# A change to a kernel

A Trainium2 kernel in raw Bass. Each change is traced through the code before it is run; then its result is given, and at the end why.

## The inputs

From the reference program:

~~~python
kernel_name = 'mk_xattn_ffn_d1_seqx_r8_2634f3'
~~~

The reference program's inputs, by name, type and shape:

~~~text
x: float32 [32, 56, 256]
ctx_2048: float32 [32, 1500, 256]
mask_BxS2_bf1: bool [32, 1500]
L0_xattn_Wq: float32 [256, 256]
L0_xattn_Wk: float32 [256, 64]
L0_xattn_Wv: float32 [256, 64]
L0_xattn_Wo: float32 [256, 256]
L0_ffn_gate_w: float32 [256, 32]
L0_ffn_wg: float32 [32, 256, 96]
L0_ffn_wu: float32 [32, 256, 96]
L0_ffn_wd: float32 [32, 96, 256]
L0_ffn_sg: float32 [256, 192]
L0_ffn_su: float32 [256, 192]
L0_ffn_sd: float32 [192, 256]
~~~

## The kernel

This version passes the check below. Parts that the changes do not touch are left out, as marked.

~~~python
from contextlib import ExitStack
import numpy as np
import concourse.bass as bass
from concourse import mybir
F32 = mybir.dt.float32
BF16 = mybir.dt.bfloat16
U8 = mybir.dt.uint8
F32R = mybir.dt.float32r
ALU = mybir.AluOpType
ACT = mybir.ActivationFunctionType
AX_X = mybir.AxisListType.X
B, NQ, D = 32, 56, 256
NK = 1500
G, J, DH = 4, 4, 16
H = G * J
T = B * NQ
NT = T // 128
BLK = 448
NBLK = T // BLK
E, TOPK, FE, FS = 32, 6, 96, 192
HID = E * FE + FS
NH = -(-HID // 128)
HP = NH * 128
EPS = 1e-5
THIRD = [(0, 512), (512, 512), (1024, NK - 1024)]
CHUNK = [(c, min(128, NK - c)) for c in range(0, NK, 128)]
NC = len(CHUNK)
QH = H * NQ
TQ = 2 * NQ
NU = 3 * 2 * G
# ... lines 31 to 51 left out
    last = sum(cost[w[0]] for w in work) - UNITS_END
    order, done, n = [], 0, 0
# ... lines 54 to 63 left out
UNITS_BEGIN, UNITS_END, UNITS_BURST = 80, 330, 2
KV_STEPS = (2, 6, 10)
ORDER = batch_order()
QBANDS = [0, 0, 0, 1, 1, 2]
NBAND = len(QBANDS)
BANDS = NBAND * DH
EXTRA = BANDS
MASKROW = EXTRA + 12
ROWS = MASKROW + 1
MASKED = -2.0 ** 100
VSTEPS = [1, 2, 4]
UP = list(range(16, 32)) * 2
CREDIT = 2
def _dram_in(nc, name, shape, dt):
    return nc.dram_tensor(name, shape, dt, kind="ExternalInput").ap()
def build(nc, x_nat, x_tr, ctx_tr, mask, w_q, w_kv, w_o, gate_w, w_moe, c_ident, c_identb, c_krows,
          c_qrows, c_sel, out_tr):
    ctx = ExitStack()
    with ctx:
        def sb(name, shape, dt, scope=ctx):
            return scope.enter_context(nc.sbuf_tensor(name, shape, dt))
        def sem(name):
            return ctx.enter_context(nc.semaphore(name))
        ident = sb("ident", [128, 128], F32)
        identb = sb("identb", [128, 128], BF16)
        wq = sb("wq", [128, 2, D], F32)
        wkv = sb("wkv", [128, 2, 128], F32)
        wo = sb("wo", [128, J, D], F32)
        gate = sb("gate", [128, 2, E], F32)
        resid = sb("resid", [128, 2, T], F32)
        attn = sb("attn", [128, J, T], F32)
        stats = sb("stats", [128, NT, 6], F32)
        mv = sb("mv", [128, NT, 2], F32)
        var = sb("var", [128, NT], F32)
        std = sb("std", [128, NT], F32)
        rstd = sb("rstd", [128, NT], F32)
        newt = sb("newt", [128, NT], F32)
        warm = sb("warm", [1, 2], F32)
        att = ExitStack()
        qst = sb("qst", [ROWS, H, T], BF16, att)
# ... lines 104 to 123 left out
        xnat = attn_flat[:, 0:NT * D].rearrange("p (n d) -> p n d", d=D)
        xnT = attn_flat[:, NT * D:NT * D + 2 * T].rearrange("p (h t) -> p h t", h=2)
# ... lines 126 to 128 left out
        att.close()
        wmoe = sb("wmoe", [128, NH, 6, 128], F32)
        assert NH * 6 * 128 * 4 <= H * T * 2 + 2 * 2 * NK * 4
        x1nat, x2T = xnat, xnT
        score = sb("score", [128, NT, E + 2], F32)
        top8 = sb("top8", [128, NT, 8], F32)
        rest = sb("rest", [128, NT, E + 2], F32)
        chosen = sb("chosen", [128, NT, E], F32)
        wsum = sb("wsum", [128, NT], F32)
        wrec = sb("wrec", [128, NT], F32)
        cres = sb("cres", [128, NT, E], F32)
        cparts = sb("cparts", [128, NT, 3 * E], BF16)
        combine = sb("combine", [3 * E + 1, T], BF16)
        sel = sb("sel", [3 * E + 1, HP], BF16)
        silu = [sb(f"silu{p}", [128, BLK], F32) for p in range(2)]
        gated = sb("gated", [128, BLK], F32)
        hid = sb("hid", [128, BLK], F32)
        x2p = [sb(f"x2p{a}", [128, 2, T], F32R) for a in range(2)]
        hidp = [[sb(f"hidp{p}{a}", [128, BLK], F32R) for a in range(2)] for p in range(2)]
        wgup = [[sb(f"wgup{p}{a}", [128, 4, 128], F32R) for a in range(2)] for p in range(2)]
        wdp = [[sb(f"wdp{p}{a}", [128, 2, 128], F32R) for a in range(2)] for p in range(2)]
        stp = [ctx.enter_context(nc.psum_tensor(f"stp{p}", [128, 2, 512], F32)) for p in range(2)]
        sbk = [ctx.enter_context(nc.psum_tensor(f"sbk{p}", [128, 512], F32)) for p in range(2)]
        obk = ctx.enter_context(nc.psum_tensor("obk", [128, 512], F32))
        misc = ctx.enter_context(nc.psum_tensor("misc", [128, 512], F32))
        sbkb = sbk[0][:, :].bitcast(BF16)
        qbank = [stp[0][:, 0, :], stp[0][:, 1, :], stp[1][:, 0, :], stp[1][:, 1, :]]
        k_parts = nc.dram_tensor("k_parts", (2, 3, DH * G, NK), BF16, kind="Internal").ap()
        q_parts = nc.dram_tensor("q_parts", (2, 128, 3, T), BF16, kind="Internal").ap()
        mask_bias = nc.dram_tensor("mask_bias", (B, NK), BF16, kind="Internal").ap()
# ... lines 159 to 168 left out
        vec = sem("vec")
        var_done = sem("var_done")
        std_done = sem("std_done")
        xn_done = sem("xn_done")
        xt_ready = sem("xt_ready")
        xt_done = sem("xt_done")
# ... lines 175 to 198 left out
        norm_step = sem("norm_step")
        y_ready = sem("y_ready")
        res_done = sem("res_done")
        x1t_ready = sem("x1t_ready")
        x1_done = sem("x1_done")
        lg_ready = sem("lg_ready")
        score_done = sem("score_done")
        cp_done = sem("cp_done")
        ct_ready = sem("ct_ready")
        ct_done = sem("ct_done")
        sel_in = sem("sel_in")
        NWP = 4
        WP = [(n * NH // NWP, (n + 1) * NH // NWP) for n in range(NWP)]
        w_in = [sem(f"w_in{n}") for n in range(NWP)]
        gu_ready = sem("gu_ready")
        x2_high = sem("x2_high")
        x2_cut = sem("x2_cut")
        gu_cut = [sem("gu_high"), sem("gu_low")]
        d_cut = [sem("d_high"), sem("d_low")]
        silu_done = sem("silu_done")
# ... lines 219 to 223 left out
        def first_batch(part):
            part(-2, -1, 0, kv=True)
        def over_batches(eng, part):
            part(-1, -1, 1, kv=True, turn=True)
            part(-1, -1, 1, nxt=True)
            part(0, 0, 0, now=True, nxt=True, turn=True, kv=True)
            part(1, 0, 1, now=True, nxt=True, turn=True, kv=True, end=True)
            with eng.Fori(1, B // 2 - 1) as i:
                for p in range(2):
                    part(2 * i + p, i, p, now=True, nxt=True, turn=True, kv=True, end=True)
            part(B - 2, B // 2 - 1, 0, now=True, nxt=True, turn=True, end=True)
            part(B - 1, B // 2 - 1, 1, now=True, end=True)
            part(B, B // 2, 0, end=True)
        def included(now, nxt, turn, kv, end):
            has = {"st": now, "pv": now, "u": nxt, "qb": nxt, "mx": nxt, "kv": kv, "last": end, "o": end}
            return [w for w in ORDER if (turn if w == ("vt", 2) else kv if w[0] == "vt" else has[w[0]])]
        def wait_weights(eng, k):
            for n, (a, _) in enumerate(WP):
                if k == a:
                    eng.wait_ge(w_in[n], 16)
        @block.sync
        def _(sync):
            def load_kvin(p):
                sync.dma_start(kvin[p][:, :, :], ctx_tr[p].rearrange("(h p) k -> p h k", p=128)) \
                    .then_inc(kvin_in[p], 16)
            sync.dma_start(maskin, mask).then_inc(mask_in, 16)
            sync.dma_start(xnat, x_nat.rearrange("(n p) d -> p n d", p=128)).then_inc(x_in, 16)
            sync.dma_start(ident[:, :], c_ident).then_inc(wkv_in, 16)
            sync.dma_start(wkv[:, :, :], w_kv.rearrange("(h p) n -> p h n", p=128)).then_inc(wkv_in, 16)
            load_kvin(0)
# ... lines 254 to 286 left out
            def row(a, r):
                return a[bass.ds(r, 1), :]
            def load_ctx(r, n):
                sync.wait_ge(kv_ready, 3 * (r - 1))
                src = ctx_tr[bass.ds(r, 1)].rearrange("o (h p) k -> p (o h) k", p=128)
                sync.dma_start(kvin[n][:, :, :], src).then_inc(kvin_in[n], 16)
# ... lines 293 to 317 left out
        def _(pe):
            def turn(src, n, banks, ready, before, base):
                pe.wait_ge(before, base + 2 * n + 2)
                if n >= 2:
                    pe.wait_ge(xt_done, base // 2 + n - 1)
                for a in range(2):
                    for h in range(2):
                        mm = pe.transpose(banks[n % 2][:, h * 256 + a * 128:h * 256 + a * 128 + 128],
                                          src[:, 2 * n + a, h * 128:h * 128 + 128], ident[:, :])
                mm.then_inc(ready, 1)
            def scores(b, p, c):
                k0, ks = CHUNK[c]
                if c == 0:
                    pe.wait_ge(qmax_done, b + 1)
                pe.wait_ge(exp_done, NC * b + c - 1 + CREDIT)
                for g in range(G):
                    mm = pe.matmul(stp[c % 2][0:ks, g // 2, (g % 2) * 224:(g % 2) * 224 + 224],
                                   kst[p][:, g, k0:k0 + ks], qb[p][:, g * 224:g * 224 + 224], start=True, stop=True)
                mm.then_inc(st_ready, 1)
# ... lines 337 to 359 left out
            def project(b, i, p, t, h):
                k0, ks = THIRD[t]
                if h == 0:
                    if not isinstance(b, int) or b or t:
                        pe.wait_ge(v_done, 4 * b + (VSTEPS[t - 1] if t else 0))
                    if t == 0:
                        pe.wait_ge(kvin_in[p], 16 * (i + 1))
                mm = pe.matmul(misc[:, 0:ks], wkv[:, h, :], kvin[p][:, h, k0:k0 + ks], start=(h == 0), stop=(h == 1))
                if h == 1:
                    mm.then_inc(kv_ready, 1)
            def turn_v(b, p, t):
                pe.wait_ge(kv_out, 2 * (3 * b + t) + 2)
                for a in range(4):
                    ks = CHUNK[4 * t + a][1]
                    mm = pe.transpose(misc[0:ks, a * 128:a * 128 + 128],
                                      kvf[(p + t) % 2][:, a * 128:a * 128 + ks], ident[:, :])
                mm.then_inc(vt_ready, 1)
            def turn_max(b):
                pe.wait_ge(nmax_step, 5 * (b + 1))
                for q in range(2 * G):
                    mm = pe.transpose(sbkb[EXTRA:EXTRA + 3, q * TQ:q * TQ + TQ], nparts[:, q, :],
                                      identb[0:TQ, 0:TQ])
                mm.then_inc(nmaxT_ready, 1)
# ... lines 383 to 402 left out
            for n in range(NT // 2):
                turn(xnat, n, sbk, xt_ready, xn_done, 0)
            pe.wait_ge(xt_done, NT // 2)
            pe.wait_ge(wq_in, 16)
            for m in range(2):
                for t in range(NBLK):
                    if m:
                        pe.wait_ge(q_out, 2 * (NBLK * (m - 1) + t + 1))
                    for h in range(2):
                        mm = pe.matmul(qbank[t][:, 0:BLK], wq[:, h, m * 128:m * 128 + 128],
                                       xnT[:, h, bass.ds(t * BLK, BLK)], start=(h == 0), stop=(h == 1))
                    mm.then_inc(q_ready, 1)
            pe.wait_ge(q_out, 4 * NBLK)
            pe.wait_ge(small_in, 48)
            pe.wait_ge(rows_in, 48)
            over_batches(pe, part)
            for t in range(NBLK):
                pe.wait_ge(norm_step, 4 * B)
                if t >= 2:
                    pe.wait_ge(res_done, t - 1)
                for h in range(2):
                    for j in range(J):
                        mm = pe.matmul(stp[t % 2][:, h, 0:BLK], wo[:, j, h * 128:h * 128 + 128],
                                       attn[:, j, bass.ds(t * BLK, BLK)], start=(j == 0), stop=(j == J - 1))
                mm.then_inc(y_ready, 1)
            pe.wait_ge(res_done, NBLK)
            for n in range(NT // 2):
                if n >= 2:
                    pe.wait_ge(x1_done, n - 1)
                for a in range(2):
                    for h in range(2):
                        c0 = (2 * n + a) * 128
                        mm = pe.transpose(sbk[n % 2][:, a * 256 + h * 128:a * 256 + h * 128 + 128],
                                          resid[:, h, c0:c0 + 128], ident[:, :])
                mm.then_inc(x1t_ready, 1)
            pe.wait_ge(x1_done, NT // 2)
            for n in range(NT // 2):
                turn(x1nat, n, sbk, xt_ready, xn_done, NT)
            pe.wait_ge(xt_done, NT)
            for n in range(NT):
                for h in range(2):
                    mm = pe.matmul(misc[:, n * E:n * E + E], x2T[:, h, n * 128:n * 128 + 128], gate[:, h, :],
                                   start=(h == 0), stop=(h == 1))
            mm.then_inc(lg_ready, 1)
            pe.wait_ge(cp_done, 1)
            pe.wait_ge(score_done, 1)
            combT = [obk[:, :].bitcast(BF16), misc[:, :].bitcast(BF16)]
            for n in range(NT):
                mm = pe.transpose(combT[n // 8][0:3 * E, n % 8 * 128:n % 8 * 128 + 128], cparts[:, n, :], identb[:, :])
            mm.then_inc(ct_ready, 1)
            pe.wait_ge(ct_done, 2)
            pe.wait_ge(sel_in, 16)
            pe.wait_ge(x2_cut, NT // 2)
            PARTS = [(0, 0), (0, 1), (1, 0)]
            def down(s, k):
                pe.wait_ge(hid_step, 4 * s + 4)
                pe.wait_ge(d_cut[1], s + 1)
                for h in range(2):
                    for n, (a, z) in enumerate(PARTS):
                        mm = pe.matmul([obk, misc][h][:, 0:BLK], wdp[k % 2][a][:, h, :], hidp[k % 2][z][:, :],
                                       start=(k == 0 and n == 0), stop=(k == NH - 1 and n == 2))
                mm.then_inc(down_done, 1)
            def tiles(t, first):
                for k in range(NH):
                    s = NH * t + k
# ... lines 468 to 488 left out
        def _(act):
            act.wait_ge(ones_set, 1)
            for n in range(CREDIT):
                nc.scalar.activation(warm[:, n:n + 1], warm[:, n:n + 1], ACT.Exp).then_inc(exp_done, 1)
            act.wait_ge(var_done, 1)
            nc.scalar.activation(std[:, :], var[:, :], ACT.Sqrt).then_inc(std_done, 1)
            def take_v(b, p, t):
                act.wait_ge(vt_ready, 3 * b + t + 1)
                for a, z, ks in ([(0, 4, 128)] if t < 2 else [(0, 3, 128), (3, 4, CHUNK[-1][1])]):
                    nc.scalar.copy(vaug[p][0:ks, 4 * t + a:4 * t + z, :, 0:DH],
                                          misc[0:ks, :].rearrange("k (c w g d) -> k c w g d", w=2, g=G, d=DH)
                                          [:, a:z, 1]).then_inc(v_done, 1)
            def part(b, i, p, now=False, nxt=False, turn=False, kv=False, end=False):
                for w in included(now, nxt, turn, kv, end):
                    if w[0] == "st":
                        c = w[1]
                        ks = CHUNK[c][1]
                        act.wait_ge(st_ready, NC * b + c + 1)
                        nc.scalar.activation(probs[c % 2][0:ks, :].rearrange("k (a n) -> k a n", a=2),
                                             stp[c % 2][0:ks, :, 0:448], ACT.Exp).then_inc(exp_done, 1)
                    elif w[0] == "vt" and w[1] == 2:
                        take_v(b + 1, (p + 1) % 2, 2)
                    elif w[0] == "vt":
                        take_v(b + 2, p, w[1])
                    elif w[0] == "kv" and w[2] == 1:
# ... lines 514 to 523 left out
                        nc.scalar.copy(kvf[n][:, 0:ts], misc[:, 0:ts]).then_inc(kv_out, 1)
            act.wait_ge(ones_set, 4)
            first_batch(part)
            for n in range(NT // 2):
                act.wait_ge(xt_ready, n + 1)
                nc.scalar.copy(xnT[:, :, n * 256:n * 256 + 256],
                               sbk[n % 2][:, :].rearrange("p (h t) -> p h t", h=2)).then_inc(xt_done, 1)
            for k in range(2 * NBLK):
                m, t = divmod(k, NBLK)
                act.wait_ge(q_ready, k + 1)
                nc.scalar.mul(qparts[m][:, 0, t * BLK:t * BLK + BLK], qbank[t][:, 0:BLK], DH ** -0.5) \
                    .then_inc(q_out, 1)
                if k >= 2:
                    act.wait_ge(q_cut, 3 * (k - 1))
                nc.scalar.mul(qf[k % 2][:, :], qbank[t][:, 0:BLK], DH ** -0.5).then_inc(q_out, 1)
            over_batches(act, part)
            for n in range(NT // 2):
                act.wait_ge(x1t_ready, n + 1)
                nc.scalar.copy(x1nat[:, 2 * n:2 * n + 2, :],
                               sbk[n % 2][:, :].rearrange("p (a d) -> p a d", a=2)).then_inc(x1_done, 1)
            act.wait_ge(var_done, 2)
            nc.scalar.activation(std[:, :], var[:, :], ACT.Sqrt).then_inc(std_done, 1)
            for n in range(NT // 2):
                act.wait_ge(xt_ready, NT // 2 + n + 1)
                nc.scalar.copy(x2p[0][:, :, n * 256:n * 256 + 256],
                               sbk[n % 2][:, :].rearrange("p (h t) -> p h t", h=2)).then_inc(x2_high, 1)
                nc.scalar.copy(x2T[:, :, n * 256:n * 256 + 256],
                               sbk[n % 2][:, :].rearrange("p (h t) -> p h t", h=2)).then_inc(xt_done, 1)
            act.wait_ge(lg_ready, 1)
            nc.scalar.activation(score[:, :, 0:E], misc[:, 0:NT * E].rearrange("p (n e) -> p n e", e=E),
                                 ACT.Sigmoid).then_inc(score_done, 1)
            def cut_gu(k):
                nc.scalar.copy(wgup[k % 2][0][:, :, :], wmoe[:, k, 0:4, :]).then_inc(gu_cut[0], 1)
            def cut_d(k):
                nc.scalar.copy(wdp[k % 2][0][:, :, :], wmoe[:, k, 4:6, :]).then_inc(d_cut[0], 1)
            def tiles(t, first):
                for k in range(NH):
                    act.wait_ge(gu_ready, NH * t + k + 1)
                    nc.scalar.activation(silu[k % 2][:, :], stp[k % 2][:, 0, 0:BLK], ACT.Silu).then_inc(silu_done, 1)
                    if first:
                        wait_weights(act, k + 2)
                    cut_gu((k + 2) % NH)
                    if not (first and k == 0):
                        cut_d((k - 1) % NH)
            wait_weights(act, 0)
            cut_gu(0)
            cut_gu(1)
# ... lines 571 to 576 left out
        def _(pool):
# ... lines 578 to 581 left out
            def take_q(b, p):
                nc.gpsimd.tensor_tensor(qs[p][:, :].rearrange("r (h q) -> r h q", h=H), qst[:, :, bass.ds(b * NQ, NQ)],
                                        zero[:, :].unsqueeze(2).to_broadcast([ROWS, H, NQ]), ALU.add) \
                    .then_inc(qs_done, 1)
            def part(b, i, p, now=False, nxt=False, turn=False, kv=False, end=False):
                for t in range(3 if kv else 0):
# ... lines 588 to 595 left out
                    nc.gpsimd.tensor_tensor(kparts[n][:, 1, 0:ts], kvf[n][0:64, 0:ts], kparts[n][:, 0, 0:ts],
                                            ALU.subtract).then_inc(k_cut, 1)
                    pool.wait_ge(k_cut, 3 * k + 2)
                    nc.gpsimd.tensor_tensor(kparts[n][:, 2, 0:ts], kres[:, 0:ts], kparts[n][:, 1, 0:ts],
                                            ALU.subtract).then_inc(k_cut, 1)
                    if now and t == 1:
                        pool.wait_ge(st_ready, NC * b + 1)
                        pool.wait_ge(qb_done, b + 1)
                        take_q(b + 2, p)
                if nxt and not now:
                    pool.wait_ge(ones_set, 4)
                    pool.wait_ge(rows_in, 48)
                    pool.wait_ge(qst_in, 16 * 2 * NBAND)
                    take_q(0, 0)
                    take_q(1, 1)
            first_batch(part)
            over_batches(pool, part)
            for n in range(NT // 2):
                pool.wait_ge(xt_done, NT // 2 + n + 1)
                c = slice(n * 256, n * 256 + 256)
                nc.gpsimd.tensor_tensor(x2p[1][:, :, c], x2T[:, :, c], x2p[0][:, :, c], ALU.subtract) \
                    .then_inc(x2_cut, 1)
            def cut_gu(s, k):
                pool.wait_ge(gu_cut[0], s + 1)
                nc.gpsimd.tensor_tensor(wgup[k % 2][1][:, :, :], wmoe[:, k, 0:4, :], wgup[k % 2][0][:, :, :],
                                        ALU.subtract).then_inc(gu_cut[1], 1)
            def cut_d(s, k):
                pool.wait_ge(d_cut[0], s + 1)
                nc.gpsimd.tensor_tensor(wdp[k % 2][1][:, :, :], wmoe[:, k, 4:6, :], wdp[k % 2][0][:, :, :],
                                        ALU.subtract).then_inc(d_cut[1], 1)
            def tiles(t, first):
                for k in range(NH):
                    s = NH * t + k
                    if first:
                        wait_weights(pool, k + 2)
                    cut_gu(s + 2, (k + 2) % NH)
                    if not (first and k == 0):
                        cut_d(s - 1, (k - 1) % NH)
# ... lines 634 to 641 left out
        def _(dve):
            step = [0]
            def own(ins):
                ins.then_inc(vec, 1)
                step[0] += 1
                return step[0]
            dve.wait_ge(mask_in, 16)
            nc.vector.tensor_scalar(maskb, maskin, -1.0, -MASKED, ALU.add, ALU.mult) \
                .then_inc(mask_cut, 1)
            def layer_norm(x, turn):
                for n in range(NT):
                    last = own(nc.vector.bn_stats(stats[:, n, :], x[:, n, :]))
                dve.wait_ge(vec, last)
                for n in range(NT):
                    last = own(nc.vector.bn_aggr(mv[:, n, :], stats[:, n, :]))
                dve.wait_ge(vec, last)
                nc.vector.tensor_scalar(var[:, :], mv[:, :, 1], EPS, None, ALU.add).then_inc(var_done, 1)
                dve.wait_ge(std_done, turn)
                dve.wait_ge(vec, own(nc.vector.reciprocal(rstd[:, :], std[:, :])))
                dve.wait_ge(vec, own(nc.vector.tensor_tensor(newt[:, :], rstd[:, :], rstd[:, :], ALU.mult)))
                dve.wait_ge(vec, own(nc.vector.tensor_tensor(newt[:, :], newt[:, :], var[:, :], ALU.mult)))
                dve.wait_ge(vec, own(nc.vector.tensor_scalar(newt[:, :], newt[:, :], -0.5, 1.5, ALU.mult, ALU.add)))
                dve.wait_ge(vec, own(nc.vector.tensor_tensor(rstd[:, :], rstd[:, :], newt[:, :], ALU.mult)))
                for n in range(NT):
                    nc.vector.tensor_scalar(x[:, n, :], x[:, n, :], mv[:, n, 0:1], rstd[:, n:n + 1],
                                            ALU.subtract, ALU.mult).then_inc(xn_done, 1)
            dve.wait_ge(x_in, 16)
            layer_norm(xnat, 1)
            for k in range(2 * NBLK):
                m, t = divmod(k, NBLK)
                q = qparts[m][:, :, t * BLK:t * BLK + BLK]
                dve.wait_ge(q_out, 2 * (k + 1))
                nc.vector.tensor_tensor(qres[:, :], qf[k % 2][:, :], q[:, 0], ALU.subtract).then_inc(q_cut, 1)
                dve.wait_ge(q_cut, 3 * k + 1)
                nc.vector.tensor_copy(q[:, 1], qres[:, :]).then_inc(q_cut, 1)
                dve.wait_ge(q_cut, 3 * k + 2)
                nc.vector.tensor_tensor(q[:, 2], qres[:, :], q[:, 1], ALU.subtract).then_inc(q_cut, 1)
                dve.wait_ge(q_cut, 3 * k + 3)
            nc.vector.memset(nmax[:, :], 0.0).then_inc(o_done, 1)
# ... lines 681 to 699 left out
            def finish(b, n):
                if n == 0:
                    dve.wait_ge(pv_ready, b + 1)
                    nc.vector.tensor_copy(attn[:, :, bass.ds(b * NQ, NQ)],
                                          obk[:, 0:224].rearrange("p (j q) -> p j q", j=J)).then_inc(norm_step, 1)
                    nc.vector.stream_shuffle(ssum, obk[:, 0:224], UP).then_inc(o_done, 1)
                elif n < 3:
                    if n == 1:
                        dve.wait_ge(o_done, b + 2)
                    c = slice((n - 1) * 112, n * 112)
                    nc.vector.reciprocal(srec[:, c], ssum[:, c]).then_inc(norm_step, 1)
                else:
                    o = attn[:, :, bass.ds(b * NQ, NQ)]
                    dve.wait_ge(norm_step, 4 * b + 3)
                    nc.vector.tensor_tensor(o, o, srec.rearrange("p (j q) -> p j q", j=J), ALU.mult) \
                        .then_inc(norm_step, 1)
            def part(b, i, p, now=False, nxt=False, turn=False, kv=False, end=False):
                bn = b + 1
                for w in included(now, nxt, turn, kv, end):
                    if w[0] == "u":
                        t, q = divmod(w[1], 2 * G)
                        dve.wait_ge(s_ready, NU * bn + w[1] + 1)
                        nc.vector.tensor_reduce(maxp[:, q, t:t + 1], sbk[w[1] % 2][0:TQ, 0:THIRD[t][1]], AX_X,
                                                ALU.max).then_inc(max_done, 1)
                    elif w[0] == "qb":
                        dve.wait_ge(qs_done, bn + 1)
# ... lines 726 to 731 left out
                        finish(b - 1, w[1])
            over_batches(dve, part)
            dve.wait_ge(resid_in, 16)
            for t in range(NBLK):
                dve.wait_ge(y_ready, t + 1)
                r = resid[:, :, bass.ds(t * BLK, BLK)]
                nc.vector.tensor_tensor(r, r, stp[t % 2][:, :, 0:BLK], ALU.add).then_inc(res_done, 1)
            dve.wait_ge(x1_done, NT // 2)
            layer_norm(x1nat, 2)
            own(nc.vector.memset(combine[3 * E:3 * E + 1, :], 1.0))
            dve.wait_ge(vec, own(nc.vector.memset(score[:, :, E:E + 2], 2.0)))
            dve.wait_ge(score_done, 1)
            for n in range(NT):
                last = own(nc.vector.max(top8[:, n, :], score[:, n, :]))
            dve.wait_ge(vec, last)
            for n in range(NT):
                last = own(nc.vector.match_replace(rest[:, n, :], top8[:, n, :], score[:, n, :], -1.0))
            own(nc.vector.tensor_reduce(wsum[:, :], top8[:, :, 2:8], AX_X, ALU.add))
            dve.wait_ge(vec, step[0])
            own(nc.vector.scalar_tensor_tensor(out=chosen[:, :, :], in0=rest[:, :, 0:E], scalar=0.0,
                                               in1=score[:, :, 0:E], op0=ALU.is_lt, op1=ALU.mult))
            dve.wait_ge(vec, own(nc.vector.tensor_scalar(wsum[:, :], wsum[:, :], 1e-20, None, ALU.add)))
            dve.wait_ge(vec, own(nc.vector.reciprocal(wrec[:, :], wsum[:, :])))
            dve.wait_ge(vec, own(nc.vector.tensor_tensor(chosen[:, :, :], chosen[:, :, :],
                                                         wrec[:, :].unsqueeze(2).to_broadcast([128, NT, E]), ALU.mult)))
            dve.wait_ge(vec, own(nc.vector.tensor_copy(cparts[:, :, 0:E], chosen[:, :, :])))
            dve.wait_ge(vec, own(nc.vector.tensor_tensor(cres[:, :, :], chosen[:, :, :], cparts[:, :, 0:E],
                                                         ALU.subtract)))
            dve.wait_ge(vec, own(nc.vector.tensor_copy(cparts[:, :, E:2 * E], cres[:, :, :])))
            nc.vector.tensor_tensor(cparts[:, :, 2 * E:3 * E], cres[:, :, :], cparts[:, :, E:2 * E], ALU.subtract) \
                .then_inc(cp_done, 1)
            dve.wait_ge(ct_ready, 1)
            for n, bank, w in [(0, obk, 1024), (1, misc, T - 1024)]:
                nc.vector.tensor_copy(combine[0:3 * E, n * 1024:n * 1024 + w],
                                      bank[:, :].bitcast(BF16)[0:3 * E, 0:w]).then_inc(ct_done, 1)
            dve.wait_ge(ct_done, 2)
            def output(t):
                dve.wait_ge(down_done, NH * (t + 1))
                for h in range(2):
                    r = resid[:, h, bass.ds(t * BLK, BLK)]
                    ins = nc.vector.tensor_tensor(r, r, [obk, misc][h][:, 0:BLK], ALU.add)
                    if h == 0:
                        ins.then_inc(vec, 1)
                ins.then_inc(out_done, 1)
            def tiles(t, first):
                for k in range(NH):
                    s = NH * t + k
                    dve.wait_ge(silu_done, s + 1)
                    nc.vector.tensor_tensor(gated[:, :], silu[k % 2][:, :], stp[k % 2][:, 1, 0:BLK],
                                            ALU.mult).then_inc(hid_step, 1)
                    dve.wait_ge(hid_step, 4 * s + 1)
                    nc.vector.tensor_tensor(hid[:, :], gated[:, :], sbk[k % 2][:, 0:BLK], ALU.mult) \
# ... lines 784 to 798 left out
def _bf16_parts(a):
    a = np.asarray(a, np.float64)
    parts = []
    for _ in range(3):
        h = a.astype(NP_BF16)
        parts.append(h)
        a = a - h.astype(np.float64)
    return parts
# ... lines 807 to 830 left out
def kernel(x, ctx_2048, mask_BxS2_bf1, L0_xattn_Wq, L0_xattn_Wk, L0_xattn_Wv, L0_xattn_Wo, L0_ffn_gate_w,
# ... lines 832 to 834 left out
    def f(a):
        return np.asarray(a)
    def wide(routed, shared):
        a = np.concatenate([f(routed).transpose(1, 0, 2).reshape(D, E * FE), f(shared)], 1)
        return np.pad(a, ((0, 0), (0, HP - HID)))
# ... lines 840 to 842 left out
    wo = np.pad(f(L0_xattn_Wo).reshape(G, J, DH, D).transpose(0, 2, 1, 3), ((0, 0), (0, DH), (0, 0), (0, 0)))
# ... lines 844 to 861 left out
    out = nc.dram_tensor("out_tr", (D, T), F32, kind="ExternalOutput").ap()
# ... lines 863 to 866 left out
~~~

## The check

Each version is built for the chip and then run in the instruction-level simulator with its race detector on. The run must end, and the outputs must be finite and agree with the reference within bounds. A version can fail by a data race, a semaphore race, a deadlock, NaN or inf, wrong values, a read of memory that it has not written, or a refusal by the build. The simulator fills memory that was never written with NaN and refuses most reads of bytes that still belong to an earlier tile.

## Change 1, to the kernel above

~~~diff
--- before.py
+++ after.py
@@ -17,6 +17,8 @@
 NT = T // 128
 BLK = 448
 NBLK = T // BLK
+TM = BLK // 4
+NM = T // TM
 E, TOPK, FE, FS = 32, 6, 96, 192
 HID = E * FE + FS
 NH = -(-HID // 128)
@@ -91,13 +93,17 @@
         wo = sb("wo", [128, J, D], F32)
         gate = sb("gate", [128, 2, E], F32)
         resid = sb("resid", [128, 2, T], F32)
-        attn = sb("attn", [128, J, T], F32)
-        stats = sb("stats", [128, NT, 6], F32)
-        mv = sb("mv", [128, NT, 2], F32)
-        var = sb("var", [128, NT], F32)
-        std = sb("std", [128, NT], F32)
-        rstd = sb("rstd", [128, NT], F32)
-        newt = sb("newt", [128, NT], F32)
+        attn_scope = ExitStack()
+        attn = sb("attn", [128, J, T], F32, attn_scope)
+        attn_scope.close()
+        x2parts = sb("x2parts", [128, 4, T], F32R)
+        x2p = [x2parts[:, 0:2, :], x2parts[:, 2:4, :]]
+        stats = sb("stats", [128, NM, 6], F32)
+        mv = sb("mv", [128, NM, 2], F32)
+        var = sb("var", [128, NM], F32)
+        std = sb("std", [128, NM], F32)
+        rstd = sb("rstd", [128, NM], F32)
+        newt = sb("newt", [128, NM], F32)
         warm = sb("warm", [1, 2], F32)
         att = ExitStack()
         qst = sb("qst", [ROWS, H, T], BF16, att)
@@ -129,21 +135,22 @@
         att.close()
         wmoe = sb("wmoe", [128, NH, 6, 128], F32)
         assert NH * 6 * 128 * 4 <= H * T * 2 + 2 * 2 * NK * 4
-        x1nat, x2T = xnat, xnT
-        score = sb("score", [128, NT, E + 2], F32)
-        top8 = sb("top8", [128, NT, 8], F32)
-        rest = sb("rest", [128, NT, E + 2], F32)
-        chosen = sb("chosen", [128, NT, E], F32)
-        wsum = sb("wsum", [128, NT], F32)
-        wrec = sb("wrec", [128, NT], F32)
-        cres = sb("cres", [128, NT, E], F32)
-        cparts = sb("cparts", [128, NT, 3 * E], BF16)
+        x1nat = sb("x1nat", [TM, NM, D], F32)
+        x2T = [sb(f"x2T{p}", [128, 2, BLK], F32) for p in range(2)]
+        score = sb("score", [TM, NM, E + 2], F32)
+        top8 = sb("top8", [TM, NM, 8], F32)
+        rest = sb("rest", [TM, NM, E + 2], F32)
+        chosen = sb("chosen", [TM, NM, E], F32)
+        wsum = sb("wsum", [TM, NM], F32)
+        wrec = sb("wrec", [TM, NM], F32)
+        share = sb("share", [TM, NM, E], F32)
+        cres = sb("cres", [TM, NM, E], F32)
+        cparts = sb("cparts", [TM, NM, 3 * E], BF16)
         combine = sb("combine", [3 * E + 1, T], BF16)
         sel = sb("sel", [3 * E + 1, HP], BF16)
         silu = [sb(f"silu{p}", [128, BLK], F32) for p in range(2)]
         gated = sb("gated", [128, BLK], F32)
         hid = sb("hid", [128, BLK], F32)
-        x2p = [sb(f"x2p{a}", [128, 2, T], F32R) for a in range(2)]
         hidp = [[sb(f"hidp{p}{a}", [128, BLK], F32R) for a in range(2)] for p in range(2)]
         wgup = [[sb(f"wgup{p}{a}", [128, 4, 128], F32R) for a in range(2)] for p in range(2)]
         wdp = [[sb(f"wdp{p}{a}", [128, 2, 128], F32R) for a in range(2)] for p in range(2)]
@@ -201,9 +208,15 @@
         res_done = sem("res_done")
         x1t_ready = sem("x1t_ready")
         x1_done = sem("x1_done")
+        x2n_done = sem("x2n_done")
+        x2t_ready = sem("x2t_ready")
+        x2_high = sem("x2_high")
+        x2T_done = sem("x2T_done")
+        x2_cut = sem("x2_cut")
         lg_ready = sem("lg_ready")
         score_done = sem("score_done")
-        cp_done = sem("cp_done")
+        chosen_done = sem("chosen_done")
+        cp_step = sem("cp_step")
         ct_ready = sem("ct_ready")
         ct_done = sem("ct_done")
         sel_in = sem("sel_in")
@@ -211,8 +224,6 @@
         WP = [(n * NH // NWP, (n + 1) * NH // NWP) for n in range(NWP)]
         w_in = [sem(f"w_in{n}") for n in range(NWP)]
         gu_ready = sem("gu_ready")
-        x2_high = sem("x2_high")
-        x2_cut = sem("x2_cut")
         gu_cut = [sem("gu_high"), sem("gu_low")]
         d_cut = [sem("d_high"), sem("d_low")]
         silu_done = sem("silu_done")
@@ -416,43 +427,77 @@
             pe.wait_ge(small_in, 48)
             pe.wait_ge(rows_in, 48)
             over_batches(pe, part)
-            for t in range(NBLK):
-                pe.wait_ge(norm_step, 4 * B)
-                if t >= 2:
-                    pe.wait_ge(res_done, t - 1)
+            def project_out(t):
                 for h in range(2):
+                    if t:
+                        pe.wait_ge(res_done, 2 * t - 1 + h)
                     for j in range(J):
-                        mm = pe.matmul(stp[t % 2][:, h, 0:BLK], wo[:, j, h * 128:h * 128 + 128],
-                                       attn[:, j, bass.ds(t * BLK, BLK)], start=(j == 0), stop=(j == J - 1))
-                mm.then_inc(y_ready, 1)
-            pe.wait_ge(res_done, NBLK)
-            for n in range(NT // 2):
-                if n >= 2:
-                    pe.wait_ge(x1_done, n - 1)
-                for a in range(2):
+                        mm = pe.matmul(stp[0][:, h, 0:BLK], wo[:, j, h * 128:h * 128 + 128],
+                                       attn[:, j, t * BLK:t * BLK + BLK], start=(j == 0), stop=(j == J - 1))
+                    mm.then_inc(y_ready, 1)
+            def turn_x1(t):
+                pe.wait_ge(res_done, 2 * (t + 1))
+                if t:
+                    pe.wait_ge(x1_done, 2 * t)
+                for a in range(4):
                     for h in range(2):
-                        c0 = (2 * n + a) * 128
-                        mm = pe.transpose(sbk[n % 2][:, a * 256 + h * 128:a * 256 + h * 128 + 128],
-                                          resid[:, h, c0:c0 + 128], ident[:, :])
+                        c0 = t * BLK + a * TM
+                        mm = pe.transpose(sbk[a // 2][0:TM, a % 2 * 256 + h * 128:a % 2 * 256 + h * 128 + 128],
+                                          resid[:, h, c0:c0 + TM], ident[:, :])
                 mm.then_inc(x1t_ready, 1)
-            pe.wait_ge(x1_done, NT // 2)
-            for n in range(NT // 2):
-                turn(x1nat, n, sbk, xt_ready, xn_done, NT)
-            pe.wait_ge(xt_done, NT)
-            for n in range(NT):
-                for h in range(2):
-                    mm = pe.matmul(misc[:, n * E:n * E + E], x2T[:, h, n * 128:n * 128 + 128], gate[:, h, :],
-                                   start=(h == 0), stop=(h == 1))
-            mm.then_inc(lg_ready, 1)
-            pe.wait_ge(cp_done, 1)
-            pe.wait_ge(score_done, 1)
-            combT = [obk[:, :].bitcast(BF16), misc[:, :].bitcast(BF16)]
-            for n in range(NT):
-                mm = pe.transpose(combT[n // 8][0:3 * E, n % 8 * 128:n % 8 * 128 + 128], cparts[:, n, :], identb[:, :])
-            mm.then_inc(ct_ready, 1)
-            pe.wait_ge(ct_done, 2)
+            def turn_x2(t):
+                pe.wait_ge(x2n_done, 4 * (t + 1))
+                if t:
+                    pe.wait_ge(x2T_done, 2 * t)
+                for a in range(4):
+                    for h in range(2):
+                        mm = pe.transpose([obk, misc][h][:, a * TM:a * TM + TM],
+                                          x1nat[:, 4 * t + a, h * 128:h * 128 + 128], ident[0:TM, 0:TM])
+                mm.then_inc(x2t_ready, 1)
+            def route(t):
+                pe.wait_ge(x2T_done, 2 * (t + 1))
+                for a in range(4):
+                    for h in range(2):
+                        n = 4 * t + a
+                        mm = pe.matmul(stp[1][0:TM, 0, n * E:n * E + E], x2T[t % 2][:, h, a * TM:a * TM + TM],
+                                       gate[:, h, :], start=(h == 0), stop=(h == 1))
+                mm.then_inc(lg_ready, 1)
+            def turn_shares(t):
+                pe.wait_ge(cp_step, 5 * (t + 1))
+                for a in range(4):
+                    c0 = t * BLK + a * TM
+                    mm = pe.transpose(combT(c0), cparts[:, 4 * t + a, :], identb[0:TM, 0:TM])
+                mm.then_inc(ct_ready, 1)
+            def combT(c0):
+                n, c = divmod(c0, T // 2)
+                return [stp[1][:, 1, :], sbk[0][:, :]][n].bitcast(BF16)[0:3 * E, c:c + TM]
+            pe.wait_ge(norm_step, 4 * B)
+            project_out(0)
+            project_out(1)
+            turn_x1(0)
+            project_out(2)
+            turn_x1(1)
+            turn_x2(0)
+            route(0)
+            project_out(3)
+            turn_x1(2)
+            turn_x2(1)
+            route(1)
+            turn_shares(0)
+            turn_x1(3)
+            turn_x2(2)
+            route(2)
+            turn_shares(1)
+            turn_x2(3)
+            route(3)
+            pe.wait_ge(x1_done, 2 * NBLK)
+            turn_shares(2)
+            turn_shares(3)
+            pe.wait_ge(score_done, NBLK)
+            pe.wait_ge(ct_done, NBLK)
+            pe.wait_ge(res_done, 2 * NBLK)
             pe.wait_ge(sel_in, 16)
-            pe.wait_ge(x2_cut, NT // 2)
+            pe.wait_ge(x2_cut, NBLK)
             PARTS = [(0, 0), (0, 1), (1, 0)]
             def down(s, k):
                 pe.wait_ge(hid_step, 4 * s + 4)
@@ -491,7 +536,7 @@
             for n in range(CREDIT):
                 nc.scalar.activation(warm[:, n:n + 1], warm[:, n:n + 1], ACT.Exp).then_inc(exp_done, 1)
             act.wait_ge(var_done, 1)
-            nc.scalar.activation(std[:, :], var[:, :], ACT.Sqrt).then_inc(std_done, 1)
+            nc.scalar.activation(std[:, 0:NT], var[:, 0:NT], ACT.Sqrt).then_inc(std_done, 1)
             def take_v(b, p, t):
                 act.wait_ge(vt_ready, 3 * b + t + 1)
                 for a, z, ks in ([(0, 4, 128)] if t < 2 else [(0, 3, 128), (3, 4, CHUNK[-1][1])]):
@@ -537,21 +582,56 @@
                     act.wait_ge(q_cut, 3 * (k - 1))
                 nc.scalar.mul(qf[k % 2][:, :], qbank[t][:, 0:BLK], DH ** -0.5).then_inc(q_out, 1)
             over_batches(act, part)
-            for n in range(NT // 2):
-                act.wait_ge(x1t_ready, n + 1)
-                nc.scalar.copy(x1nat[:, 2 * n:2 * n + 2, :],
-                               sbk[n % 2][:, :].rearrange("p (a d) -> p a d", a=2)).then_inc(x1_done, 1)
-            act.wait_ge(var_done, 2)
-            nc.scalar.activation(std[:, :], var[:, :], ACT.Sqrt).then_inc(std_done, 1)
-            for n in range(NT // 2):
-                act.wait_ge(xt_ready, NT // 2 + n + 1)
-                nc.scalar.copy(x2p[0][:, :, n * 256:n * 256 + 256],
-                               sbk[n % 2][:, :].rearrange("p (h t) -> p h t", h=2)).then_inc(x2_high, 1)
-                nc.scalar.copy(x2T[:, :, n * 256:n * 256 + 256],
-                               sbk[n % 2][:, :].rearrange("p (h t) -> p h t", h=2)).then_inc(xt_done, 1)
-            act.wait_ge(lg_ready, 1)
-            nc.scalar.activation(score[:, :, 0:E], misc[:, 0:NT * E].rearrange("p (n e) -> p n e", e=E),
-                                 ACT.Sigmoid).then_inc(score_done, 1)
+            def take_x1(t):
+                act.wait_ge(x1t_ready, t + 1)
+                for a in range(2):
+                    nc.scalar.copy(x1nat[:, 4 * t + 2 * a:4 * t + 2 * a + 2, :],
+                                   sbk[a][0:TM, :].rearrange("p (a d) -> p a d", a=2)).then_inc(x1_done, 1)
+            def root(t):
+                c = slice(4 * t, 4 * t + 4)
+                act.wait_ge(var_done, t + 2)
+                nc.scalar.activation(std[0:TM, c], var[0:TM, c], ACT.Sqrt).then_inc(std_done, 1)
+            def take_x2(t):
+                act.wait_ge(x2t_ready, t + 1)
+                if t >= 2:
+                    act.wait_ge(lg_ready, t - 1)
+                    act.wait_ge(x2_cut, t - 1)
+                for h in range(2):
+                    nc.scalar.copy(x2T[t % 2][:, h, :], [obk, misc][h][:, 0:BLK]).then_inc(x2T_done, 1)
+                act.wait_ge(x2T_done, 2 * (t + 1))
+                for h in range(2):
+                    nc.scalar.copy(x2p[0][:, h, t * BLK:t * BLK + BLK], x2T[t % 2][:, h, :]).then_inc(x2_high, 1)
+            def take_scores(t):
+                act.wait_ge(lg_ready, t + 1)
+                nc.scalar.activation(score[:, 4 * t:4 * t + 4, 0:E],
+                                     stp[1][0:TM, 0, 4 * t * E:4 * (t + 1) * E].rearrange("p (n e) -> p n e", e=E),
+                                     ACT.Sigmoid).then_inc(score_done, 1)
+            def take_shares(t):
+                n, c = divmod(t * BLK, T // 2)
+                act.wait_ge(ct_ready, t + 1)
+                nc.scalar.copy(combine[0:3 * E, t * BLK:t * BLK + BLK],
+                               [stp[1][:, 1, :], sbk[0][:, :]][n].bitcast(BF16)[0:3 * E, c:c + BLK]) \
+                    .then_inc(ct_done, 1)
+            take_x1(0)
+            root(0)
+            take_x1(1)
+            root(1)
+            take_x2(0)
+            take_scores(0)
+            take_x1(2)
+            root(2)
+            take_x2(1)
+            take_scores(1)
+            take_shares(0)
+            take_x1(3)
+            root(3)
+            take_x2(2)
+            take_scores(2)
+            take_shares(1)
+            take_x2(3)
+            take_scores(3)
+            take_shares(2)
+            take_shares(3)
             def cut_gu(k):
                 nc.scalar.copy(wgup[k % 2][0][:, :, :], wmoe[:, k, 0:4, :]).then_inc(gu_cut[0], 1)
             def cut_d(k):
@@ -610,11 +690,24 @@
                     take_q(1, 1)
             first_batch(part)
             over_batches(pool, part)
-            for n in range(NT // 2):
-                pool.wait_ge(xt_done, NT // 2 + n + 1)
-                c = slice(n * 256, n * 256 + 256)
-                nc.gpsimd.tensor_tensor(x2p[1][:, :, c], x2T[:, :, c], x2p[0][:, :, c], ALU.subtract) \
+            for t in range(NBLK):
+                c = slice(t * BLK, t * BLK + BLK)
+                pool.wait_ge(x2_high, 2 * (t + 1))
+                nc.gpsimd.tensor_tensor(x2p[1][:, :, c], x2T[t % 2][:, :, :], x2p[0][:, :, c], ALU.subtract) \
                     .then_inc(x2_cut, 1)
+                n = slice(4 * t, 4 * t + 4)
+                w = wrec[:, n].unsqueeze(2).to_broadcast([TM, 4, E])
+                pool.wait_ge(chosen_done, t + 1)
+                nc.gpsimd.tensor_tensor(share[:, n], chosen[:, n], w, ALU.mult).then_inc(cp_step, 1)
+                pool.wait_ge(cp_step, 5 * t + 1)
+                nc.gpsimd.tensor_copy(cparts[:, n, 0:E], share[:, n]).then_inc(cp_step, 1)
+                pool.wait_ge(cp_step, 5 * t + 2)
+                nc.gpsimd.tensor_tensor(cres[:, n], share[:, n], cparts[:, n, 0:E], ALU.subtract).then_inc(cp_step, 1)
+                pool.wait_ge(cp_step, 5 * t + 3)
+                nc.gpsimd.tensor_copy(cparts[:, n, E:2 * E], cres[:, n]).then_inc(cp_step, 1)
+                pool.wait_ge(cp_step, 5 * t + 4)
+                nc.gpsimd.tensor_tensor(cparts[:, n, 2 * E:3 * E], cres[:, n], cparts[:, n, E:2 * E], ALU.subtract) \
+                    .then_inc(cp_step, 1)
             def cut_gu(s, k):
                 pool.wait_ge(gu_cut[0], s + 1)
                 nc.gpsimd.tensor_tensor(wgup[k % 2][1][:, :, :], wmoe[:, k, 0:4, :], wgup[k % 2][0][:, :, :],
@@ -648,25 +741,27 @@
             dve.wait_ge(mask_in, 16)
             nc.vector.tensor_scalar(maskb, maskin, -1.0, -MASKED, ALU.add, ALU.mult) \
                 .then_inc(mask_cut, 1)
-            def layer_norm(x, turn):
-                for n in range(NT):
-                    last = own(nc.vector.bn_stats(stats[:, n, :], x[:, n, :]))
+            def layer_norm(x, rows, tiles, turn, done):
+                c = slice(tiles[0], tiles[-1] + 1)
+                r = slice(0, rows)
+                for n in tiles:
+                    last = own(nc.vector.bn_stats(stats[r, n, :], x[:, n, :]))
                 dve.wait_ge(vec, last)
-                for n in range(NT):
-                    last = own(nc.vector.bn_aggr(mv[:, n, :], stats[:, n, :]))
+                for n in tiles:
+                    last = own(nc.vector.bn_aggr(mv[r, n, :], stats[r, n, :]))
                 dve.wait_ge(vec, last)
-                nc.vector.tensor_scalar(var[:, :], mv[:, :, 1], EPS, None, ALU.add).then_inc(var_done, 1)
+                nc.vector.tensor_scalar(var[r, c], mv[r, c, 1], EPS, None, ALU.add).then_inc(var_done, 1)
                 dve.wait_ge(std_done, turn)
-                dve.wait_ge(vec, own(nc.vector.reciprocal(rstd[:, :], std[:, :])))
-                dve.wait_ge(vec, own(nc.vector.tensor_tensor(newt[:, :], rstd[:, :], rstd[:, :], ALU.mult)))
-                dve.wait_ge(vec, own(nc.vector.tensor_tensor(newt[:, :], newt[:, :], var[:, :], ALU.mult)))
-                dve.wait_ge(vec, own(nc.vector.tensor_scalar(newt[:, :], newt[:, :], -0.5, 1.5, ALU.mult, ALU.add)))
-                dve.wait_ge(vec, own(nc.vector.tensor_tensor(rstd[:, :], rstd[:, :], newt[:, :], ALU.mult)))
-                for n in range(NT):
-                    nc.vector.tensor_scalar(x[:, n, :], x[:, n, :], mv[:, n, 0:1], rstd[:, n:n + 1],
-                                            ALU.subtract, ALU.mult).then_inc(xn_done, 1)
+                dve.wait_ge(vec, own(nc.vector.reciprocal(rstd[r, c], std[r, c])))
+                dve.wait_ge(vec, own(nc.vector.tensor_tensor(newt[r, c], rstd[r, c], rstd[r, c], ALU.mult)))
+                dve.wait_ge(vec, own(nc.vector.tensor_tensor(newt[r, c], newt[r, c], var[r, c], ALU.mult)))
+                dve.wait_ge(vec, own(nc.vector.tensor_scalar(newt[r, c], newt[r, c], -0.5, 1.5, ALU.mult, ALU.add)))
+                dve.wait_ge(vec, own(nc.vector.tensor_tensor(rstd[r, c], rstd[r, c], newt[r, c], ALU.mult)))
+                for n in tiles:
+                    nc.vector.tensor_scalar(x[:, n, :], x[:, n, :], mv[r, n, 0:1], rstd[r, n:n + 1],
+                                            ALU.subtract, ALU.mult).then_inc(done, 1)
             dve.wait_ge(x_in, 16)
-            layer_norm(xnat, 1)
+            layer_norm(xnat, 128, range(NT), 1, xn_done)
             for k in range(2 * NBLK):
                 m, t = divmod(k, NBLK)
                 q = qparts[m][:, :, t * BLK:t * BLK + BLK]
@@ -732,39 +827,45 @@
                         finish(b - 1, w[1])
             over_batches(dve, part)
             dve.wait_ge(resid_in, 16)
-            for t in range(NBLK):
-                dve.wait_ge(y_ready, t + 1)
-                r = resid[:, :, bass.ds(t * BLK, BLK)]
-                nc.vector.tensor_tensor(r, r, stp[t % 2][:, :, 0:BLK], ALU.add).then_inc(res_done, 1)
-            dve.wait_ge(x1_done, NT // 2)
-            layer_norm(x1nat, 2)
             own(nc.vector.memset(combine[3 * E:3 * E + 1, :], 1.0))
             dve.wait_ge(vec, own(nc.vector.memset(score[:, :, E:E + 2], 2.0)))
-            dve.wait_ge(score_done, 1)
-            for n in range(NT):
-                last = own(nc.vector.max(top8[:, n, :], score[:, n, :]))
-            dve.wait_ge(vec, last)
-            for n in range(NT):
-                last = own(nc.vector.match_replace(rest[:, n, :], top8[:, n, :], score[:, n, :], -1.0))
-            own(nc.vector.tensor_reduce(wsum[:, :], top8[:, :, 2:8], AX_X, ALU.add))
-            dve.wait_ge(vec, step[0])
-            own(nc.vector.scalar_tensor_tensor(out=chosen[:, :, :], in0=rest[:, :, 0:E], scalar=0.0,
-                                               in1=score[:, :, 0:E], op0=ALU.is_lt, op1=ALU.mult))
-            dve.wait_ge(vec, own(nc.vector.tensor_scalar(wsum[:, :], wsum[:, :], 1e-20, None, ALU.add)))
-            dve.wait_ge(vec, own(nc.vector.reciprocal(wrec[:, :], wsum[:, :])))
-            dve.wait_ge(vec, own(nc.vector.tensor_tensor(chosen[:, :, :], chosen[:, :, :],
-                                                         wrec[:, :].unsqueeze(2).to_broadcast([128, NT, E]), ALU.mult)))
-            dve.wait_ge(vec, own(nc.vector.tensor_copy(cparts[:, :, 0:E], chosen[:, :, :])))
-            dve.wait_ge(vec, own(nc.vector.tensor_tensor(cres[:, :, :], chosen[:, :, :], cparts[:, :, 0:E],
-                                                         ALU.subtract)))
-            dve.wait_ge(vec, own(nc.vector.tensor_copy(cparts[:, :, E:2 * E], cres[:, :, :])))
-            nc.vector.tensor_tensor(cparts[:, :, 2 * E:3 * E], cres[:, :, :], cparts[:, :, E:2 * E], ALU.subtract) \
-                .then_inc(cp_done, 1)
-            dve.wait_ge(ct_ready, 1)
-            for n, bank, w in [(0, obk, 1024), (1, misc, T - 1024)]:
-                nc.vector.tensor_copy(combine[0:3 * E, n * 1024:n * 1024 + w],
-                                      bank[:, :].bitcast(BF16)[0:3 * E, 0:w]).then_inc(ct_done, 1)
-            dve.wait_ge(ct_done, 2)
+            def add_attention(t):
+                for h in range(2):
+                    dve.wait_ge(y_ready, 2 * t + h + 1)
+                    r = resid[:, h, t * BLK:t * BLK + BLK]
+                    nc.vector.tensor_tensor(r, r, stp[0][:, h, 0:BLK], ALU.add).then_inc(res_done, 1)
+            def norm(t):
+                dve.wait_ge(x1_done, 2 * (t + 1))
+                layer_norm(x1nat, TM, range(4 * t, 4 * t + 4), t + 2, x2n_done)
+            def choose(t):
+                c = slice(4 * t, 4 * t + 4)
+                dve.wait_ge(score_done, t + 1)
+                for n in range(4 * t, 4 * t + 4):
+                    last = own(nc.vector.max(top8[:, n, :], score[:, n, :]))
+                dve.wait_ge(vec, last)
+                total = own(nc.vector.tensor_reduce(wsum[:, c], top8[:, c, 2:8], AX_X, ALU.add))
+                for n in range(4 * t, 4 * t + 4):
+                    last = own(nc.vector.match_replace(rest[:, n, :], top8[:, n, :], score[:, n, :], -1.0))
+                dve.wait_ge(vec, total)
+                total = own(nc.vector.tensor_scalar(wsum[:, c], wsum[:, c], 1e-20, None, ALU.add))
+                dve.wait_ge(vec, total)
+                total = own(nc.vector.reciprocal(wrec[:, c], wsum[:, c]))
+                dve.wait_ge(vec, total)
+                nc.vector.scalar_tensor_tensor(out=chosen[:, c, :], in0=rest[:, c, 0:E], scalar=0.0,
+                                               in1=score[:, c, 0:E], op0=ALU.is_lt, op1=ALU.mult) \
+                    .then_inc(chosen_done, 1)
+            add_attention(0)
+            add_attention(1)
+            norm(0)
+            add_attention(2)
+            norm(1)
+            choose(0)
+            add_attention(3)
+            norm(2)
+            choose(1)
+            norm(3)
+            choose(2)
+            choose(3)
             def output(t):
                 dve.wait_ge(down_done, NH * (t + 1))
                 for h in range(2):
~~~

### Trace

1. Hunks in order.
 - Constants: `TM` = 112, `NM` = 16.
 - SBUF: `attn` gets its own scope, closed at once. `x2parts` (F32R) follows it and holds both `x2p` halves. The norm statistics grow to 16 tiles.
 - Late buffers: separate `x1nat`, two `x2T`, new `share`, and [112,16,..] routing tensors. The old `x2p` allocation goes.
 - Semaphores: `x2n_done`, `x2t_ready`, `x2T_done`, `chosen_done` and `cp_step` are new; `cp_done` goes.
 - PE: the tail becomes `project_out`, `turn_x1`, `turn_x2`, `route`, `turn_shares`, interleaved per 448-column block.
 - ACT: `take_x1`, `root`, `take_x2`, `take_scores`, `take_shares`.
 - Pool: the low part of x2, then the share products and bf16 splits.
 - DVE: `layer_norm` takes ranges, the memsets move earlier, and `add_attention`, `norm`, `choose` are new.

2. Space. T = 1792. The old `x2p` took 2*2*1792*4 = 28672 bytes, now laid over `attn` (4*1792*4 = 28672, equal). Added: `x1nat` 16384, `x2T` 7168, `share` 2048, routing growth 1520, statistics 96. The sum is 27216, below what was freed. The attention-phase peak grows by at most 96 bytes, but its total cannot be formed.

3. Does writing `x2p` destroy `attn` before it is read? `x2p[0][:, h, block t]` lies exactly on `attn[:, h, block t]`, and `x2p[1]` on j = 2, 3 of the same columns. Only `project_out(t)` reads block t. `take_x2(t)` waits `x2t_ready` t+1, from `turn_x2(t)`, which stands after `project_out(t)` on PE. At t = 0, `project_out(1)` reads only columns 448 on. Pool's write follows `x2_high` 2(t+1). Closed.

4. Old tenants under the late buffers. `score` and `combine` shift to other attention bytes, and the memsets now run before `y_ready`. By then DVE has waited `pv_ready` B in `finish(B-1, 0)`, so the last PV matmuls and the exps that fed them are done. The `sel` load and its wait are in left-out lines; no finding can rest on them.

5. `project_out` on `stp[0]`. t = 1, h = 0 waits `res_done` 1; h = 1 waits 2; t = 3 waits 5 and 6. `add_attention` increments once per half, so each half's bank has been read. `y_ready` reaches 2t+h+1 as waited.

6. Could the interleaving deadlock?
 - PE runs out(0), out(1), x1(0); DVE add(0), add(1) feed it. `take_x1(0)` gives `x1_done` 2, `norm(0)` gives `var_done` 2, `root(0)` gives `std_done` 2, which is turn 0+2.
 - Middle: `root(1)` needs `var_done` 3, from `norm(1)` after add(2), which needs `y_ready` 6 from out(2); PE issues that before x1(1).
 - `root(2)` needs `norm(2)`, after `choose(0)` and add(3). Their sources `route(0)` and out(3) stand before x1(2).
 - `turn_shares(0)` needs `cp_step` 5, from `choose(0)`, with `x2_high` 2 already up.
 - `root(3)` needs `norm(3)` after `choose(1)`, which needs `score_done` 2; `take_scores(1)` stands earlier on ACT.
 - Last: `take_x2(3)` needs `lg_ready` 2 and `x2_cut` 2, both old.
 There is no cycle.

7. `x2T` reuse. At t = 2, `lg_ready` 1 shows that PE has read slot 0 and `x2_cut` 1 shows that Pool has. The `x2p` copies wait `x2T_done` 2(t+1). `turn_x2(t)` overwrites `obk` and `misc` only after `x2T_done` 2t, when the PSUM reads are done.

8. DVE and Pool chains. In `choose`, the wait after the `wsum` add covers the four `match_replace` operations issued before it. `wrec` is waited for before `chosen` is written, and `chosen_done` follows. Pool's five steps wait 5t+1 to 5t+4, and PE waits 5t+5. Pool touches SBUF only, which the Trainium skill requires. Row 96 of `combine` reaches PE through `res_done` 8, which comes after the memset on DVE.

9. Logits bank `stp[1][:, 0]`. `route(1)` writes columns 128 to 255 while `take_scores(0)` reads 0 to 127 of the same bank. Is that ordered? `route(1)` waits `x2T_done` 4, from `take_x2(1)`, which follows `take_scores(0)` on ACT. The skill calls ACT strict FIFO, so the read is over. `route(2)` and `route(3)` close the same way.

10. Share banks. `divmod(c0, 896)` puts blocks 0 and 1 in `stp[1][:, 1]`, and blocks 2 and 3 in `sbk[0]`. `turn_shares(1)` follows `route(2)`, which waits `x2T_done` 6. `take_x2(2)` comes after `take_shares(0)` on ACT, so that pair is ordered.

11. Blocks 2 and 3. The PE lines are `pe.wait_ge(x1_done, 2 * NBLK)`, `turn_shares(2)`, `turn_shares(3)`. The first frees `sbk[0]` from `take_x1(3)`. `turn_shares(2)` writes bf16 columns 0 to 447 and sets `ct_ready` 3, and ACT's `take_shares(2)` then reads them. `turn_shares(3)` writes columns 448 to 895 of that bank, on the same partitions 0 to 95. Its only wait is `cp_step` 20.
 What lies behind 20? Pool at t = 3: `x2_high` 8 (`take_x2(3)`) and `chosen_done` 4 (`choose(3)`, behind `score_done` 4 from `take_scores(3)`). All of these ACT operations stand before `take_shares(2)`. No wait carries `ct_done` 3 back to PE before `pe.wait_ge(ct_done, NBLK)`, which is after the write. So a TensorE write and a ScalarE read of one bank and the same quadrants are unordered. The PSUM page of the Trainium skill says that such a pair collides even at disjoint columns.

12. Would timing hide it? Block 3's Pool chain holds a large subtract and five more operations after block 2's chain, so the copy normally ends first. A detector working from simulated overlap, or from bytes alone, would see nothing. One working from ordering per bank would report it.

13. The rest. At the hand-over to `tiles`, PE waits `score_done` 4, `ct_done` 4, `res_done` 8 and `x2_cut` 4, so all banks are free. Transposes [128,112] to [112,128] and [112,96] to [96,112] match `ident[0:TM, 0:TM]` and `identb[0:TM, 0:TM]`. bf16 column starts are multiples of 112, hence even and word aligned.

14. Weighing. Space, waits, values and counts hold on the printed lines. The one fault is step 11: `sbk[0]`, written by `turn_shares(3)` while `take_shares(2)` may be reading. It is possible rather than certain in time, but nothing orders it. The forecast is a PSUM bank conflict, with a pass remaining plausible if only real overlap or shared bytes count.

Verdict before the run: it fails with a data race (chance of passing: 42 in 100).

### Result

The version failed with a data race.

~~~text
PsumBankConflict: PSUM bank conflict (core 0): PE WRITE(sbk0) and the earlier Activation READ(sbk0) both use PSUM bank 4, partitions 0-31, and nothing orders them: the earlier instruction is Activation instruction #765 and engine PE is only synchronized with Activation instructions through #764.
Prior Instruction I-4123 : ACT TensorCopy wait:S[ct_ready]>=3 out=[dt.bfloat16@combine_set+896:[[1792, 96], [1, 448]]] in=[dt.bfloat16@sbk0_set:[[1024, 96], [1, 448]]]  update:S[ct_done]++1
Current Instruction I-2154 :  PE Matmult wait:S[cp_step]>=20 out=[dt.bfloat16@sbk0_set+448:[[1024, 96], [1, 112]]] in=[dt.bfloat16@identb_set:[[128, 112], [1, 112]], dt.bfloat16@cparts_set+1152:[[1536, 112], [1, 96]]] start_tensor_calc=True stop_tensor_calc=True is_transpose=True tile_size=(128, 128) tile_position=(0, 0) 
~~~

## Trying a fix

Step 11 found this. The PE write behind `cp_step` 20, at `sbk0_set+448`, is the first transpose of `turn_shares(3)`. The earlier read behind `ct_ready` 3 is the copy of `take_shares(2)`, Activation #765, while PE is synchronized only through #764.

~~~diff
--- before.py
+++ after.py
@@ -493,4 +493,5 @@
             pe.wait_ge(x1_done, 2 * NBLK)
             turn_shares(2)
+            pe.wait_ge(ct_done, 3)
             turn_shares(3)
             pe.wait_ge(score_done, NBLK)
~~~

`ct_done` 3 is raised by `take_shares(2)`, so its read of `sbk[0]` ends before `turn_shares(3)` writes. That copy needs only `ct_ready` 3, already issued by PE, so no cycle forms. The fourth increment follows `ct_ready` 4 and hence this wait, so the count is not raced. The other printed bank reuses are ordered by `x2T_done` or `x1_done`. What remains is a fault in the hand-over to `tiles` or in the left-out loads, which the stop may have hidden. Chance of passing: 88 in 100.

The patched version passed the check.

The run confirms that the wait for `ct_done` 3 orders the reported pair and that no later fault appears in the check; the patched version was not run on a chip. The forecast's "ordered by `x2T_done` or `x1_done`" is too narrow: `stp[0]` in `project_out` is ordered by `res_done`. The patch cures the fault. It forbids only the overlap of `take_shares(2)` with `turn_shares(3)`, which is the reported conflict itself. A wait for `ct_done` t inside `turn_shares` would also serve.

## Why change 1 failed

The deciding rule goes by bank and 32-partition quadrant, not by bytes; it stands in the PSUM page of the Trainium skill. Before the change, `ct_ready` was raised once, after all transposes, so no transpose of shares into a bank could follow the start of its copy out, and the later matmuls into those banks waited for `ct_done` 2.

On a chip an overlap would raise `PSUM_COLLISION` and corrupt the read. Pool's chain probably spaces the two apart, but nothing guarantees it (not run).

The trace in hindsight. The forecast was right, and step 11 decided it. One detail is false, without effect on the verdict: step 13 matches the [128,112] to [112,128] transposes with `ident[0:TM, 0:TM]`, but `turn_x1` passes `ident[:, :]` for them, and `ident[0:TM, 0:TM]` serves `turn_x2`, which goes from [112,128] to [128,112]. The sum 27216 in step 2, the waits 1, 2, 5 and 6 in step 5 and the orders in steps 9 and 10 all recount. The result settles the doubt of step 12: the checker goes by ordering per bank, not by shared bytes. The patched version keeps blocks 0 and 1 in one bank without a further wait and passes, which agrees with step 10. The `sel` load in step 4 and the attention-phase total in step 2 rest on left-out lines, and the verdict did not lean on them.

To carry over. When one final transpose-and-evacuate step is split into blocks, check for each two blocks that share a PSUM bank and a 32-partition quadrant that the later block's TensorE write and the earlier block's copy out are ordered one way or the other, directly or through other engines, even where the columns are disjoint.
